# A change to a kernel

A Trainium2 kernel in raw Bass. Each change is traced through the code before it is run; then its result is given, and at the end why.

## The kernel

This version passes the check below. Parts that the changes do not touch are left out, as marked.

~~~python
# ... lines 1 to 4 stand in the diff
F32 = mybir.dt.float32
BF16 = mybir.dt.bfloat16
U16 = mybir.dt.uint16
U32 = mybir.dt.uint32
ALU = mybir.AluOpType
ACT = mybir.ActivationFunctionType
AX = mybir.AxisListType
P = 128
B = 16
D = 256
DC = D // P
BANK = 512
EPS = 1e-5
# ... lines 18 to 28 left out
class Count:
    def __init__(self, sem, base, unit):
        self.sem, self.base, self.unit = sem, base, unit
    def at(self, n):
        return self.base + n * self.unit
class Signals:
    def __init__(self, nc, ctx):
        self.nc, self.ctx, self.shared, self.ends = nc, ctx, {}, {}
        self.taken = {}
    def begin(self):
        self.taken = {}
    def new(self, name):
        sem = self.ctx.enter_context(self.nc.semaphore(name))
        self.ends[sem] = 0
        return sem
    def claim(self, name, n, unit=1, own=False):
        if own:
            sem = self.new(name)
        else:
            words = name.split("_")
            kind = words[1] if words[1] in ("d", "p", "v", "a", "g") else words[0]
            pool, at = self.shared.setdefault(kind, []), self.taken.get(kind, 0)
            if at == len(pool):
                pool.append(self.new(f"{name}_{len(pool)}"))
            sem = pool[at]
            self.taken[kind] = at + 1
        c = Count(sem, self.ends[sem], unit)
        self.ends[sem] += n * unit
        return c
class Chain:
    def __init__(self, engine, sem):
        self.engine, self.sem, self.n = engine, sem, 0
# ... lines 61 to 64 left out
    def after(self, n=None):
        self.engine.wait_ge(self.sem, self.n if n is None else n)
class Core:
# ... lines 68 to 74 stand in the diff
        self.ones = self.sb("ones", [P, P])
        self.half_pow = self.sb("half_pow", [P, 2 * B])
        self.zero = self.sb("zero", [P, FILL])
# ... lines 78 to 85 left out
        self.stages = 0
        sem = lambda n: self.sig.claim(n, 0, own=True).sem
        self.dve = Chain(nc.vector, sem("dve_order"))
        self.act = Chain(nc.scalar, sem("act_order"))
# ... lines 90 to 95 stand in the diff
class Stage:
    def sp(self, sp):
        pass
    def pe(self, t):
        pass
    def dve(self, v):
        pass
    def act(self, a):
        pass
    def pool(self, g):
        pass
class Load(Stage):
    def __init__(self, k, whole=False):
        self.k, self.whole = k, whole
    def sp(self, sp):
# ... lines 111 to 113 left out
        sp.dma_start(k.ones[:, :], k.A["c_ones"]).then_inc(k.d_const.sem, 16)
# ... lines 115 to 133 left out
class Store(Stage):
    def __init__(self, k):
        self.k = k
# ... lines 137 to 142 left out
def constants():
# ... lines 144 to 146 left out
    c["c_tri"] = np.triu(np.ones((P, P), np.float32))
# ... lines 148 to 161 left out
class TernaryWeights:
    PIECE = 768
    def __init__(self, k, names, width, count, least):
        self.k, self.names, self.width, self.count, self.least = k, names, width, count, least
# ... lines 166 to 186 stand in the diff
                yield
        c.after()
# ... lines 189 to 201 stand in the diff
                c.after()
                c.mark(v.tensor_scalar(x, x, self.inv[:, j:j + 1], TO_INT, ALU.mult, ALU.add))
                yield
                c.after()
                c.mark(v.tensor_scalar(x, x, TO_INT, 1.0, ALU.subtract, ALU.min))
                yield
                c.after()
                x = v.tensor_scalar(y, x, -1.0, None, ALU.max)
                if j == 2 and at == self.pieces[-1][0]:
                    x.then_inc(self.v_w16.sem, 1)
                else:
                    c.mark(x)
                yield
# ... lines 215 to 222 stand in the diff
        self.NS = self.heads // self.J
        self.ROWS, self.MROWS = 6 * hd, 9 * (layer == 3)
        self.scale = float(hd) ** -0.5
        self.NH = B * self.heads
        self.NST = 3 if layer != 2 else 6
        self.NV = 5 if layer != 2 else 9
        self.NB = 2 if layer != 2 else 4
        self.ctx = ExitStack()
        self.order()
    def steps(self):
        return range(-self.LEAD, self.NH + self.SUM + 6)
    def starts(self, t, after):
        b, rest = divmod(t - after + self.LEAD, self.heads)
        return b if rest == 0 and 0 <= b < B else None
# ... lines 237 to 245 left out
    def side(self, t):
        if self.eighth(t, 5) is not None:
            yield "N", self.eighth(t, 5)
        if self.starts(t, 0) is not None:
            yield "V", self.starts(t, 0)
        if self.layer == 0 and self.starts(t, 6) is not None:
            yield "C", self.starts(t, 6)
        if self.layer == 0 and self.starts(t, 9) is not None:
            yield "X", self.starts(t, 9)
        if self.layer == 3 and self.starts(t, 8) is not None:
# ... lines 256 to 270 stand in the diff
        s = lambda name, shape, dt=F32: k.sb(f"a{layer}_{name}", shape, dt, self.ctx)
        self.ctx_t, self.xn = s("ctx", [P, self.NB, D]), s("xn", [P, self.NB, D])
# ... lines 273 to 285 left out
        self.cut = k.nc.dram_tensor(f"cut_{layer}", (B, 2, P, 6, D), BF16, kind="Internal").ap()
        self.o_out = k.nc.dram_tensor(f"o_{layer}", (B, heads, 32, D), F32, kind="Internal").ap()
# ... lines 288 to 301 left out
    def signals(self):
        claim, NH, layer = self.k.sig.claim, self.NH, self.layer
# ... lines 304 to 320 left out
        self.p_m, self.v_m = claim("a_p_m", len(self.uses)), claim("a_v_m", len(self.by_dve))
# ... lines 322 to 324 left out
        self.v_var, self.g_pow, self.v_x, self.a_V, self.v_on = (claim(f"a_{n}", B) for n in ("v_var", "g_pow", "v_x", "a_V", "v_on"))
# ... lines 326 to 333 stand in the diff
        for w, stack in enumerate((self.stack_q, self.stack_k)):
            rows = self.cut[b, w].rearrange("(s j d) c n -> j (d c) s n", j=J, d=self.hd)
            for j in range(J):
                row = 64 * j + self.ROWS
                loads.append((stack[64 * j:row, i, :, :], rows[j]))
                if self.layer == 3:
                    loads.append((stack[row:row + self.MROWS, i, :, :],
                                  self.m_out[b, w].unsqueeze(1).to_broadcast([self.MROWS, self.NS, D])))
        return loads
    def rows(self, h, more=0):
# ... lines 344 to 346 left out
        A, layer = self.k.A, self.layer
# ... lines 348 to 365 left out
        for _ in range(3):
# ... lines 367 to 386 left out
        for _ in late:
# ... lines 388 to 395 left out
    def load_ctx(self, sp, b):
# ... lines 397 to 399 left out
        if b >= self.NB and self.layer != 2:
            last = "C" if self.layer == 0 else "Q"
            sp.wait_ge(self.p_m.sem, self.p_m.at(self.uses[last, b - self.NB] + 1))
        dst = self.QK[:, i, 1, :] if self.layer == 2 else self.ctx_t[:, i, :]
        sp.dma_start(dst, self.k.A["ctx"][:, b, :]).then_inc(self.d_ctx[i].sem, 16)
# ... lines 405 to 408 left out
        both = self.parts[:, i].rearrange("p w c n -> p (w c) n")
# ... lines 410 to 426 left out
    def load_share(self, sp, b):
# ... lines 428 to 431 left out
        rows = self.o_out[b][:, self.hd, :].rearrange("h (c w) -> h c w", c=P // self.heads)
        sp.dma_start(self.share[:, i, :], rows).then_inc(self.d_share[i].sem, 16)
# ... lines 434 to 456 left out
    def scores(self, t, h, w):
# ... lines 458 to 473 left out
        for n in range(2):
            if first:
                rows, slot = self.rows(h)
# ... lines 477 to 481 left out
            if second:
                rows, slot = self.rows(w, self.NX)
# ... lines 484 to 501 left out
    def side_bank(self, t, use):
        n = self.uses[use]
        if n:
            what, at = self.sequence[n - 1]
            if what == "N":
                t.wait_ge(self.a_nm.sem, self.a_nm.at(at + 1))
            elif what == "V":
                t.wait_ge(self.a_V.sem, self.a_V.at(at + 1))
            else:
                t.wait_ge(self.v_m.sem, self.v_m.at(self.by_dve[what, at] + 1))
        return self.k.bank[7]
# ... lines 513 to 520 stand in the diff
            for n in range(2):
                x = t.transpose(pt[:, n * P:(n + 1) * P], self.nm_part[:, at % 2, n].rearrange("p j c h -> p (j c h)"), k.ident16[:, :])
            x.then_inc(self.p_m.sem, 1)
        if what == "V":
# ... lines 525 to 533 left out
            x.then_inc(self.p_m.sem, 1)
        if what in "XCQ":
            if what != "C":
                t.wait_ge(self.v_x.sem, self.v_x.at(at + 1))
            wa, wb, xa, xb = {"X": (0, 1, self.xn, self.xn), "C": (2, 3, self.ctx_t, self.ctx_t), "Q": (0, 1, self.xn, self.ctx_t)}[what]
            t.matmul(ps[:, 0:D], self.W[:, wa, :], xa[:, i, :], start=True, stop=True)
            t.matmul(ps[:, D:2 * D], self.W[:, wb, :], xb[:, i, :], start=True, stop=True).then_inc(self.p_m.sem, 1)
        if what == "W":
            t.wait_ge(self.v_on.sem, self.v_on.at(at + 1))
# ... lines 543 to 566 stand in the diff
        if self.layer == 3:
            m_val, m_part, m_rest = self.m_val, self.m_part, self.m_rest
# ... lines 569 to 598 left out
        g, at = divmod(h, 8)
# ... lines 600 to 604 left out
    def filled(self, v, use):
        v.wait_ge(self.p_m.sem, self.p_m.at(self.uses[use] + 1))
        return self.k.bank[7]
    def side_vectors(self, v, t):
        k, layer, X, c = self.k, self.layer, self.k.X, self.k.dve
        at = self.starts(t, 0)
# ... lines 611 to 622 left out
        at = self.starts(t, 4)
        if at is not None:
# ... lines 625 to 628 left out
            if at >= self.NB and layer != 2:
                v.wait_ge(self.p_m.sem, self.p_m.at(self.uses["X" if layer == 0 else "Q", at - self.NB] + 1))
            dst = self.QK[:, i, 0, :] if layer == 2 else self.xn[:, i, :]
            v.tensor_scalar(dst, X[:, at, :], m[:, 0:1], m[:, 3:4], ALU.subtract, ALU.mult).then_inc(self.v_x.sem, 1)
        for w, what, after in ((1, "C", 7), (0, "X", 10)):
            at = self.starts(t, after)
            if at is not None and layer == 0:
# ... lines 636 to 640 left out
                v.scalar_tensor_tensor(self.t1[:, i, w, :], ps[:, D:2 * D], self.bias[:, 2 * w + 1:2 * w + 2], self.rot[:, 1, :],
                                       ALU.add, ALU.mult).then_inc(self.v_m.sem, 1)
        at = self.starts(t, 9)
        if at is not None and layer == 3:
# ... lines 645 to 648 left out
            v.scalar_tensor_tensor(self.QK[:, i, 1, :], ps[:, D:2 * D], self.bias[:, 1:2], self.mrow[:, at, :],
                                   ALU.add, ALU.mult).then_inc(self.v_m.sem, 1)
        at = self.ended(t, self.VALUES + 14)
# ... lines 652 to 661 left out
        at = self.ended(t, self.SUM)
        if at is not None:
# ... lines 664 to 666 left out
            if at >= self.NB and layer == 0:
                v.wait_ge(self.p_m.sem, self.p_m.at(self.uses["W", at - self.NB] + 1))
# ... lines 669 to 671 left out
        at = self.ended(t, self.SUM + 3)
        if at is not None and layer == 0:
            ps = self.filled(v, ("W", at))
            v.scalar_tensor_tensor(X[:, at, :], ps[:, 0:D], self.bias[:, 4:5], X[:, at, :], ALU.add, ALU.add).then_inc(self.v_m.sem, 1)
# ... lines 676 to 683 stand in the diff
            if self.eighth(t, 7) is not None:
                self.store_maxima(a, self.eighth(t, 7))
# ... lines 686 to 694 left out
    def store_mask_rows(self, a):
        a.wait_ge(self.v_mask.sem, self.v_mask.at(1))
        for side, rows in enumerate(([(0, 0), (0, 0), (0, 0), (1, 0), (1, 0), (2, 0), None, None, None],
                                     [(0, 1), (1, 1), (2, 1), (0, 1), (1, 1), (0, 1), (0, 2), (1, 2), (2, 2)])):
            for r, src in enumerate(rows):
# ... lines 700 to 706 left out
    def copy_maxima(self, a, g):
        a.wait_ge(self.p_m.sem, self.p_m.at(self.uses["N", g] + 1))
# ... lines 709 to 722 left out
    def copy_V(self, a, b):
        i, ps = b % self.NV, self.k.bank[7]
        a.wait_ge(self.p_m.sem, self.p_m.at(self.uses["V", b] + 1))
# ... lines 726 to 744 left out
    def first_part(self, a, b):
# ... lines 746 to 751 left out
        if self.layer == 3:
            a.wait_ge(self.v_m.sem, self.v_m.at(self.by_dve["Q", b] + 1))
# ... lines 754 to 756 left out
    def pool(self, g):
        k, layer, c = self.k, self.layer, self.k.pool
        g.wait_ge(k.v_const.sem, k.v_const.at(3))
        if self.pairs:
            self.pairs.gather(g, 0)
            self.pairs.gather(g, 1)
        for t in self.steps():
# ... lines 764 to 766 left out
            if at is not None:
                m = self.mv[:, at, :]
                g.wait_ge(self.v_var.sem, self.v_var.at(at + 1))
# ... lines 770 to 777 stand in the diff
                    g.wait_ge(self.v_m.sem, self.v_m.at(self.by_dve[what, at] + 1))
                    x, y = self.QK[:, at % self.NB, w, :], self.t1[:, at % self.NB, w, :]
                    g.tensor_tensor(x, x, y, ALU.add).then_inc(self.g_qk.sem, 1)
            at = self.starts(t, 14)
            if at is not None:
# ... lines 783 to 785 left out
                c.after()
                c.mark(g.tensor_copy(self.parts[:, i, :, 1, :], self.rest[:, i, :, :]))
# ... lines 788 to 793 stand in the diff
                g.tensor_tensor(k.X[:, at, :], k.X[:, at, :], self.On[:, at % self.NB, :], ALU.add).then_inc(self.g_X.sem, 1)
    def clear_V(self, g, i):
# ... lines 796 to 798 left out
    def cut_maxima(self, g, n):
# ... lines 800 to 803 left out
        if n >= 2:
            g.wait_ge(self.p_m.sem, self.p_m.at(self.uses["N", n - 2] + 1))
# ... lines 806 to 812 left out
class Combine:
    def __init__(self, k):
        self.k = k
    def allocate(self, ctx):
        self.slot = self.k.sb("slot", [P, B, TOP_K], U32, ctx)
        self.wts = self.k.sb("wts", [P, B, 8], F32, ctx)
    def signals(self):
        claim = self.k.sig.claim
        self.d_row = [claim(f"c_d_row{j}", B, 16, own=True) for j in range(TOP_K)]
        self.v_add = claim("c_v_add", B * TOP_K, own=True)
    def gather(self, g, rows, b, j):
        if b:
            g.wait_ge(self.v_add.sem, self.v_add.at(TOP_K * (b - 1) + j + 1))
        at = bass.IndirectOffsetOnAxis(ap=self.slot[:, b, j:j + 1], axis=0)
        g.indirect_dma_start(rows[:, j, :], None, self.k.obuf, at, bounds_check=SLOTS, oob_is_err=False).then_inc(self.d_row[j].sem, 16)
    def add(self, v, rows, b, j):
# ... lines 829 to 832 left out
        v.scalar_tensor_tensor(X[:, b, :], rows[:, j, :], self.wts[:, b, j:j + 1], X[:, b, :], ALU.mult, ALU.add).then_inc(self.v_add.sem, 1)
class Fp8Weights:
# ... lines 835 to 838 left out
    def __init__(self, k):
        self.k = k
        self.cuts = [(j, c_, col) for j, (name, at, width) in enumerate(self.PARTS)
                     for c_ in range(DC) for col in range(at, at + width, self.STG)]
    def allocate(self, ctx):
        s = lambda name, shape, dt=F32: self.k.sb(f"f_{name}", shape, dt, ctx)
        self.lnwb = s("lnwb", [P, 2, D])
        self.ins, self.rins = s("ins", [P, 4, DC]), s("rins", [P, 4, DC])
        self.hln = s("hln", [P, 8])
        self.ws, self.ws2, self.wins = s("ws", [P, 6]), s("ws2", [P, 6]), s("wins", [P, 4, DC])
        self.smooth, self.rsmooth = s("smooth", [P, 2 * HEADS1]), s("rsmooth", [P, 2 * HEADS1])
        self.w3 = s("w3", [P, 3, DC, self.NW], BF16)
        self.wkv, self.wmean = s("wkv", [P, DC, 2 * self.NK]), s("wmean", [P, DC, GROUPS1])
    def allocate_staging(self, ctx):
        s = lambda name, n: self.k.sb(f"f_{name}", [P, n, self.STG], F32, ctx)
        self.stage, self.rest = s("stage", 2), s("rest", 3)
        self.mean = self.k.sb("f_mean", [P, 2, self.STG // HD1], F32, ctx)
    def signals(self):
        claim, n = self.k.sig.claim, len(self.cuts)
        self.d_par, self.v_par = claim("f_d_par", 6, 16), claim("f_v_par", 1)
        self.d_kv = claim("f_d_kv", 1, 16)
        self.d_st = [claim(f"f_d_st{i}", n // 2, 16) for i in range(2)]
        self.a_scaled, self.v_centred, self.a_w0, self.v_rest, self.a_w1, self.v_w2 = (
            claim(f"f_{x}", n) for x in ("a_scaled", "v_centred", "a_w0", "v_rest", "a_w1", "v_w2"))
    def load_parameters(self, sp):
        A = self.k.A
# ... lines 865 to 868 left out
    def load(self, sp, n):
        _, c_, col = self.cuts[n]
        if n >= 2:
            sp.wait_ge(self.v_centred.sem, self.v_centred.at(n - 1))
        sp.dma_start(self.stage[:, n % 2, :], self.k.A["w_in"][:, c_, col:col + self.STG]).then_inc(self.d_st[n % 2].sem, 16)
# ... lines 874 to 890 left out
        for at in (0, 4):
# ... lines 892 to 895 left out
    def part(self, n, m):
        _, _, col = self.cuts[n]
        return self.w3[:, m, self.cuts[n][1], col:col + self.STG]
    def scaled(self, a, n):
        j, c_, _ = self.cuts[n]
# ... lines 901 to 932 left out
def pieces(n):
    return [(i, min(P, n - i)) for i in range(0, n, P)]
TILES = SLOTS // P
class MoeTop6(Stage):
# ... lines 937 to 944 left out
    def __init__(self, k, combine, fp8):
        self.k, self.combine, self.fp8 = k, combine, fp8
        self.ctx = ExitStack()
    def allocate(self):
# ... lines 949 to 978 left out
        self.rows_out = k.obuf[0:SLOTS, :].rearrange("(e s p) d -> e p s d", e=N_EXP, p=P)
        self.signals()
    def signals(self):
        claim, G = self.k.sig.claim, self.GROUPS
# ... lines 983 to 997 left out
        self.p_xT, self.a_xT, self.p_ea, self.p_eb, self.p_ed, self.v_oe = (
            claim(n, E) for n in ("m_p_xT", "m_a_xT", "m_p_ea", "m_p_eb", "m_p_ed", "m_v_oe"))
# ... lines 1000 to 1002 left out
    def sp(self, sp):
        A = self.k.A
# ... lines 1005 to 1008 left out
        sp.dma_start(self.count[:, :], A["c_count"]).then_inc(self.d_par.sem, 16)
# ... lines 1010 to 1038 left out
        A, r2 = self.k.A, e % self.R2
# ... lines 1040 to 1085 left out
        ps = self.at_bank(g)
# ... lines 1087 to 1093 left out
        ps = self.at_bank_of_counts(g)
# ... lines 1095 to 1106 left out
        ps = self.k.bank[0]
# ... lines 1108 to 1141 left out
        ps = self.k.bank[6 + pair]
# ... lines 1143 to 1150 left out
    def expert_in(self, t, e):
        i, r = e % 2, e % self.R
        ps = self.k.bank[6 + i]
# ... lines 1154 to 1156 left out
        else:
            t.wait_ge(self.a_xT.sem, self.a_xT.at(e - 1))
# ... lines 1159 to 1161 left out
        x.then_inc(self.p_xT.sem, 1)
    def expert_up(self, t, e):
        i, r = e % 2, e % self.R
        t.wait_ge(self.a_xT.sem, self.a_xT.at(e + 1))
# ... lines 1166 to 1169 left out
        for ps, at, w, done in ((pa[:, 0:CAP], 0, P, None), (pa[0:self.W13 - 2 * P, CAP:2 * CAP], 2 * P, self.W13 - 2 * P, self.p_ea),
                                (pb[:, 0:CAP], P, P, self.p_eb)):
# ... lines 1172 to 1177 left out
        ps = self.k.bank[4 + i]
# ... lines 1179 to 1187 left out
    def dve(self, v):
# ... lines 1189 to 1197 left out
        v.tensor_copy(self.ones16[:, :], k.ones[:, :]).then_inc(self.v_one.sem, 1)
# ... lines 1199 to 1249 left out
        at = slice(bs[0], bs[-1] + 1)
# ... lines 1251 to 1258 left out
    def weights(self, v, g):
# ... lines 1260 to 1337 left out
        ps = self.k.bank[0][:, 0:P]
# ... lines 1339 to 1345 left out
        ps, c = self.k.bank[0], self.k.dve
# ... lines 1347 to 1424 left out
    def copy_xeT(self, a, e):
        i = e % 2
        a.wait_ge(self.p_xT.sem, self.p_xT.at(e + 1))
        if e >= 2:
            a.wait_ge(self.p_eb.sem, self.p_eb.at(e - 1))
        a.copy(self.xeT[:, i, :, :].rearrange("p c s -> p (c s)"), self.k.bank[6 + i][:, :]).then_inc(self.a_xT.sem, 1)
# ... lines 1431 to 1437 left out
    def store(self, a, e):
        i = e % 2
        a.wait_ge(self.v_oe.sem, self.v_oe.at(e + 1))
        a.dma_start(self.rows_out[e], self.oe[:, i, :, :]).then_inc(self.d_oe[i].sem, 16)
    def pool(self, g):
# ... lines 1443 to 1449 left out
        for e in range(N_EXP):
            r = e % self.R
            if e >= self.R:
                g.wait_ge(self.p_xT.sem, self.p_xT.at(e - self.R + 1))
# ... lines 1454 to 1457 left out
class Pairs:
    RO, RR = 4, 4
    def __init__(self, k):
        self.k = k
        self.rows_out = k.nc.dram_tensor("top2_out", (MoeTop2.NT * P, D), F32, kind="Internal").ap()
    def allocate(self, ctx):
        s = lambda name, shape, dt=F32: self.k.sb(f"pair_{name}", shape, dt, ctx)
        self.place, self.pr, self.rows = s("place", [P, B, 2], U32), s("pr", [P, 4, B]), s("rows", [P, self.RR, 2, D])
        self.oe = self.rows[:, :, 0, :]
    def signals(self):
        claim, NT = self.k.sig.claim, MoeTop2.NT
        self.n_oe = [-(-(NT - i) // self.RO) for i in range(self.RO)]
        self.d_oe = [claim(f"pair_d_oe{i}", self.n_oe[i], 16, own=True) for i in range(self.RO)]
        self.d_row = [claim(f"pair_d_row{i}", B // self.RR * 2, 16, own=True) for i in range(self.RR)]
        self.v_sum = claim("pair_v_sum", B, own=True)
    def gather(self, g, b):
        r = b % self.RR
        if b == 0:
            for i in range(self.RO):
                g.wait_ge(self.d_oe[i].sem, self.d_oe[i].at(self.n_oe[i]))
        if b >= self.RR:
            g.wait_ge(self.v_sum.sem, self.v_sum.at(b - self.RR + 1))
        for j in range(2):
            at = bass.IndirectOffsetOnAxis(ap=self.place[:, b, j:j + 1], axis=0)
            g.indirect_dma_start(self.rows[:, r, j, :], None, self.rows_out, at, bounds_check=MoeTop2.NT * P - 1,
                                 oob_is_err=False).then_inc(self.d_row[r].sem, 16)
    def add(self, v, b):
        X, c, r = self.k.X, self.k.dve, b % self.RR
        v.wait_ge(self.d_row[r].sem, self.d_row[r].at(2 * (b // self.RR + 1)))
        c.mark(v.scalar_tensor_tensor(X[:, b, :], self.rows[:, r, 0, :], self.pr[:, 2, b:b + 1], X[:, b, :], ALU.mult, ALU.add))
        c.after()
        v.scalar_tensor_tensor(X[:, b, :], self.rows[:, r, 1, :], self.pr[:, 3, b:b + 1], X[:, b, :],
                               ALU.mult, ALU.add).then_inc(self.v_sum.sem, 1)
        v.wait_ge(self.v_sum.sem, self.v_sum.at(b + 1))
class MoeTop2(Stage):
    NE, HC, LIMIT, NG = 8, 2, 7.0, 4
# ... lines 1494 to 1501 stand in the diff
        NE, NG, HC, NT = self.NE, self.NG, self.HC, self.NT
        s = lambda name, shape, dt=F32: self.k.sb(f"n_{name}", shape, dt, self.ctx)
        self.xn, self.xnT = s("xn", [P, B, D]), s("xnT", [P, 2, DC, NG, P])
        self.wr, self.expert = s("wr", [P, DC, NE]), s("expert", [P, N_EXP])
        self.count, self.lane = s("count", [P, P]), s("lane", [P, 1])
# ... lines 1507 to 1509 left out
        self.pr = self.pairs.pr
        self.hot, self.hotw = s("hot", [P, B, 2, NE]), s("hotw", [P, B, 2, NE])
        self.hit, self.before = s("hit", [P, B, NE], BF16), s("before", [P, B + 1, NE], BF16)
# ... lines 1513 to 1521 left out
        self.wgu, self.wd = s("wgu", [P, NE, DC, 2 * D]), s("wd", [P, NE, HC, D])
# ... lines 1523 to 1528 stand in the diff
        self.d_par, self.d_w = claim("d_par", 5, 16), claim("n_d_w", 2 * self.NE, 16)
        self.d_rows = claim("n_d_rows", G, 16)
        self.d_xe = [claim(f"n_d_xe{i}", -(-(NT - i) // self.RX), 16, own=True) for i in range(self.RX)]
        self.pairs.signals()
        self.d_oe = self.pairs.d_oe
# ... lines 1534 to 1540 left out
        self.p_xT, self.a_xT, self.p_up, self.a_sg, self.v_h, self.p_hT, self.a_hT, self.p_dn, self.v_oe = (
            claim(n, NT) for n in ("n_p_xT", "n_a_xT", "p_ua", "a_sg", "v_h", "n_p_hT", "n_a_hT", "p_dn", "n_v_oe"))
    def sp(self, sp):
        A = self.k.A
# ... lines 1545 to 1547 left out
        sp.dma_start(self.count[:, :], A["c_count"]).then_inc(self.d_par.sem, 16)
        sp.dma_start(self.lane[:, :], A["c_lane"]).then_inc(self.d_par.sem, 16)
        self.load_experts(sp, range(0, 4))
        for g in range(self.GROUPS):
            bs = slice(self.NG * g, self.NG * (g + 1))
# ... lines 1553 to 1560 stand in the diff
        for e in experts:
            sp.dma_start(self.wgu[:, e, :, :], self.k.A["Wgu"][e]).then_inc(self.d_w.sem, 16)
            sp.dma_start(self.wd[:, e, :, :], self.k.A["Wd"][e]).then_inc(self.d_w.sem, 16)
    def pe(self, t):
# ... lines 1565 to 1572 left out
        self.totals(t)
        self.tokens(t)
# ... lines 1575 to 1580 stand in the diff
                own[i - 1] = t.value_load(self.own[0:1, i - 1:i], min_val=0, max_val=self.NE - 1)
                self.up(t, i - 1, own[i - 1])
            if 0 <= i - 2 < self.NT:
# ... lines 1584 to 1589 stand in the diff
            n, b0, ps = 2 * g + pair, 4 * g + 2 * pair, self.k.bank[pair]
            if g:
# ... lines 1592 to 1597 left out
        ps = self.k.bank[2 + g % 2]
# ... lines 1599 to 1607 left out
        ps = self.k.bank[4 + g % 2][:, 0:self.NG * self.NE]
# ... lines 1609 to 1628 left out
    def rows_T(self, t, j):
        ps = self.k.bank[j % 2]
# ... lines 1631 to 1633 left out
        else:
            t.wait_ge(self.a_xT.sem, self.a_xT.at(j - 1))
        for c_ in range(DC):
            x = t.transpose(ps[:, c_ * P:(c_ + 1) * P], self.xe[:, j % self.RX, c_ * P:(c_ + 1) * P], self.k.ident[:, :])
        x.then_inc(self.p_xT.sem, 1)
    def up(self, t, j, e):
        ps = self.k.bank[2 + j % 2]
        t.wait_ge(self.a_xT.sem, self.a_xT.at(j + 1))
        if j == 0:
            t.wait_ge(self.d_w.sem, self.d_w.at(2 * self.NE))
# ... lines 1644 to 1652 left out
        ps = self.k.bank[4 + j % 2]
# ... lines 1654 to 1662 left out
        ps = self.k.bank[6 + j % 2]
# ... lines 1664 to 1672 left out
    def dve(self, v):
# ... lines 1674 to 1680 left out
        for g in range(self.GROUPS + 1):
            if g < self.GROUPS:
                self.choose(v, g)
            if g == self.GROUPS:
                self.layout(v)
# ... lines 1686 to 1698 stand in the diff
        for b in bs:
            c.mark(v.bn_stats(self.stats[:, b, :], X[:, b, :]))
# ... lines 1701 to 1705 left out
    def constants(self, v):
# ... lines 1707 to 1711 left out
        v.tensor_copy(self.ones16[:, :], self.k.ones[:, :]).then_inc(self.v_one.sem, 1)
# ... lines 1713 to 1777 left out
        for _ in shape[1:]:
# ... lines 1779 to 1784 left out
        n, before = self.tiles[:, 0, :], self.tiles[:, 1, :]
# ... lines 1786 to 1874 left out
    def copy_rows(self, a, j):
        a.wait_ge(self.p_xT.sem, self.p_xT.at(j + 1))
        if j >= self.RT:
            a.wait_ge(self.p_up.sem, self.p_up.at(j - self.RT + 1))
        a.copy(self.xeT[:, j % self.RT, :, :].rearrange("p c t -> p (c t)"), self.k.bank[j % 2][:, 0:D]).then_inc(self.a_xT.sem, 1)
# ... lines 1880 to 1889 left out
    def pool(self, g):
# ... lines 1891 to 1896 left out
        for j in range(self.NT):
            r = j % self.RX
            if j >= self.RX:
                g.wait_ge(self.p_xT.sem, self.p_xT.at(j - self.RX + 1))
# ... lines 1901 to 1903 left out
class Bitnet(Stage):
    I, IC = I2, I2 // P
    def __init__(self, k, ternary):
        self.k, self.ternary = k, ternary
        self.ctx = ExitStack()
    def allocate(self):
        I = self.I
        s = lambda name, shape, dt=F32: self.k.sb(f"b_{name}", shape, dt, self.ctx)
        self.lnw = s("lnw", [P, I])
        self.wgate, self.wup = (self.ternary.w16[:, j, :].rearrange("p (c i) -> p c i", c=DC) for j in range(2))
        self.wdown = self.ternary.w16[:, 2, :].rearrange("p (c d) -> p c d", c=self.IC)
        self.stats, self.mv = s("stats", [P, B, 6]), s("mv", [P, B, 4])
        self.xn, self.xq, self.xqT = s("xn", [P, 2, D]), s("xq", [P, 2, D], BF16), s("xqT", [P, 3, D], BF16)
        self.sc = s("sc", [P, B, 12])
        self.sil, self.h, self.sq = s("sil", [P, 2, BANK]), s("h", [P, 4, I]), s("sq", [P, I])
        self.hq, self.hqT = s("hq", [P, 2, I], BF16), s("hqT", [P, 2, I], BF16)
        self.signals()
    def signals(self):
        claim = self.k.sig.claim
        self.d_par = claim("d_par", 1, 16)
        self.v_var, self.g_pow = claim("v_var", B), claim("g_rstd", B)
        self.v_rx, self.a_rx, self.v_xq, self.p_xT, self.a_xT = (claim(n, B) for n in ("b_v_rx", "b_a_rx", "b_v_xq", "p_tr", "a_T"))
        self.p_ua, self.p_ub, self.a_sil, self.v_h = (claim(n, 2 * B) for n in ("p_ua", "p_ub", "a_sg", "v_h"))
        self.a_sq, self.v_ms, self.g_ms = (claim(n, B) for n in ("b_a_sq", "b_v_ms", "b_g_ms"))
        self.v_rh, self.a_rh, self.v_hq, self.p_hT, self.a_hT = (claim(n, B) for n in ("b_v_rh", "b_a_rh", "b_v_hq", "b_p_hT", "b_a_hT"))
        self.p_dn, self.v_dn = claim("p_dn", B), claim("v_dn", B)
    def steps(self):
# ... lines 1931 to 1934 left out
    def pe(self, t):
        t.wait_ge(self.ternary.v_w16.sem, self.ternary.v_w16.at(1))
        for b_in, b_hid, _, b_q, b_dn in self.steps():
# ... lines 1938 to 1950 left out
            if b_in is not None:
                t.wait_ge(self.v_xq.sem, self.v_xq.at(b_in + 1))
                if b_in:
                    t.wait_ge(self.a_xT.sem, self.a_xT.at(b_in))
# ... lines 1955 to 1957 left out
                x.then_inc(self.p_xT.sem, 1)
    def hidden(self, t, b, n):
        if n == 0:
            t.wait_ge(self.a_xT.sem, self.a_xT.at(b + 1))
# ... lines 1962 to 2054 left out
    def act(self, a):
        sc = self.sc
        for b_in, b_hid, b_nm, b_q, _ in self.steps():
# ... lines 2058 to 2075 left out
            if b_in is not None:
# ... lines 2077 to 2079 left out
                a.wait_ge(self.p_xT.sem, self.p_xT.at(b_in + 1))
                if b_in >= 3:
                    a.wait_ge(self.p_ub.sem, self.p_ub.at(2 * (b_in - 2)))
                a.copy(self.xqT[:, b_in % 3, :], self.k.bank[6][:, 0:P].bitcast(BF16)).then_inc(self.a_xT.sem, 1)
# ... lines 2084 to 2089 left out
        for b_in, _, b_nm, _, _ in self.steps():
# ... lines 2091 to 2097 left out
class TernaryFfn(Stage):
    NG, HT = 4, HT3
    def __init__(self, k, ternary):
        self.k, self.ternary = k, ternary
        self.ctx = ExitStack()
    def allocate(self):
        HT = self.HT
        s = lambda name, shape, dt=F32: self.k.sb(f"t_{name}", shape, dt, self.ctx)
        w16 = self.ternary.w16
        self.w1, self.w3 = (w16[:, j, :].rearrange("p (c i) -> p c i", c=DC) for j in range(2))
        self.w2 = w16[:, 2, :].rearrange("p (c d) -> p c d", c=HT)
        self.stats, self.mv, self.rstd = s("stats", [P, B, 6]), s("mv", [P, B, 2]), s("rstd", [P, B])
        self.xn, self.xf, self.xr = s("xn", [P, B, D]), s("xf", [P, 2, DC, BANK]), s("xr", [P, DC, BANK])
        self.xs, self.gs = s("xs", [P, 2, 3, DC, BANK], BF16), s("gs", [P, 2, 3, HT, BANK], BF16)
        self.sg, self.gf, self.gr = s("sg", [P, 2, BANK]), s("gf", [P, 3, BANK]), s("gr", [P, 3, BANK])
        self.signals()
    def signals(self):
        claim, NG, HT = self.k.sig.claim, self.NG, self.HT
        self.v_var, self.g_rstd, self.v_n = claim("v_var", 1), claim("g_rstd", 1), claim("v_n", B)
        self.p_tr, self.a_T = claim("p_tr", B // 2), claim("a_T", B // 2)
        self.a_x0, self.v_x1, self.a_x1, self.v_x2 = (claim(n, NG) for n in ("t_a_x0", "t_v_x1", "t_a_x1", "t_v_x2"))
        self.p_ua, self.p_ub, self.a_sg, self.v_g = (claim(n, NG * HT) for n in ("p_ua", "p_ub", "a_sg", "v_h"))
        self.a_g0, self.v_g1, self.a_g1, self.v_g2 = (claim(n, NG * HT) for n in ("t_a_g0", "t_v_g1", "t_a_g1", "t_v_g2"))
        self.p_dn, self.v_dn = claim("p_dn", 2 * NG), claim("v_dn", 2 * NG)
    def steps(self):
# ... lines 2123 to 2125 left out
    def pe(self, t):
        self.transposes(t, 0, 0)
        self.transposes(t, 0, 1)
        t.wait_ge(self.ternary.v_w16.sem, self.ternary.v_w16.at(1))
# ... lines 2130 to 2137 left out
        m, b0, ps = 2 * g + pair, 4 * g + 2 * pair, self.k.bank[6 + pair]
# ... lines 2139 to 2149 left out
        for w, ps, done, read in ((self.w1, self.k.bank[2 * r], self.p_ua, self.a_sg), (self.w3, self.k.bank[2 * r + 1], self.p_ub, self.v_g)):
# ... lines 2151 to 2158 left out
        ps = self.k.bank[4 + pair]
# ... lines 2160 to 2178 left out
        for _ in self.head(v, 0):
# ... lines 2180 to 2229 left out
    def add(self, v, g, pair):
# ... lines 2231 to 2233 left out
        v.scalar_tensor_tensor(x, self.k.bank[4 + pair][:, :], self.ternary.m[:, 2:3], x, ALU.mult, ALU.add).then_inc(self.v_dn.sem, 1)
    def act(self, a):
        for _ in self.copies(a, 0):
# ... lines 2237 to 2267 left out
    def silu(self, a, g, n):
# ... lines 2269 to 2272 left out
        a.activation(self.sg[:, m % 2, :], self.k.bank[2 * (m % 2)][:, :], ACT.Silu, scale=self.ternary.m[:, 0:1]).then_inc(self.a_sg.sem, 1)
# ... lines 2274 to 2286 left out
class Fp8Attention(Stage):
# ... lines 2288 to 2297 left out
    def __init__(self, k, combine, fp8):
        self.k, self.combine, self.fp8 = k, combine, fp8
        self.ctx = ExitStack()
# ... lines 2301 to 2325 left out
    def steps(self):
# ... lines 2327 to 2339 left out
    def allocate(self):
# ... lines 2341 to 2351 left out
        self.rows = s("rows", [P, TOP_K, D])
# ... lines 2353 to 2356 left out
    def signals(self):
        claim, NU = self.k.sig.claim, self.NU
        count = {c: sum(self.kind(x) == c for x in self.items) for c in "NVO"}
        self.d_pj = claim("f_d_pj", 8, 16, own=True)
        self.d_ctx = [claim(f"a_d_ctx{i}", B // 2, 16) for i in range(2)]
        self.v_eps = claim("f_v_eps", 1)
        self.v_var, self.g_rstd, self.v_n = claim("v_var", 2 * B), claim("g_rstd", 2 * B), claim("v_n", B)
        self.v_zm, self.g_z, self.v_z = (claim(f"f_{n}", B) for n in ("v_zm", "g_z", "v_z"))
        self.p_turn, self.a_turn = claim("p_tr", len(self.turn_of)), claim("a_T", len(self.turn_of))
        self.p_pj = claim("p_ua", len(self.items))
        self.a_sq, self.v_hv, self.v_hn = claim("a_sg", count["N"]), claim("f_v_hv", count["N"]), claim("f_v_hn", count["N"])
        self.g_hr, self.a_V, self.v_out = claim("f_g_hr", count["N"]), claim("f_a_V", count["V"]), claim("v_dn", count["O"])
        self.p_S, self.v_max, self.a_exp, self.v_rs, self.g_P, self.p_o, self.a_cb, self.v_cm, self.g_c, self.v_cb = (
            claim(n, NU) for n in ("a_p_S", "a_v_max", "a_a_exp", "f_v_rs", "f_g_P", "a_p_O", "f_a_cb", "f_v_cm", "f_g_c", "f_v_cb"))
# ... lines 2371 to 2403 left out
        ps = self.turning(t, ("z", b))
# ... lines 2405 to 2408 left out
        ps = self.turning(t, ("P", u))
# ... lines 2410 to 2415 left out
        ps = self.turning(t, item)
# ... lines 2417 to 2422 left out
        ps = self.k.bank[5 + u % 2]
# ... lines 2424 to 2434 left out
        t.wait_ge(self.a_turn.sem, self.a_turn.at(self.turn_of["P", u] + 1))
# ... lines 2436 to 2447 left out
    def output(self, t, item):
        b, _, quarter = item
        u0 = 8 * b + 2 * quarter
        ps = self.bank_of[item]
# ... lines 2452 to 2462 left out
        ps = self.bank_of[item]
# ... lines 2464 to 2558 left out
    def clip_z(self, v, b):
        c = self.k.dve
        zb, zm, _ = self.z_flat(b)
# ... lines 2562 to 2594 left out
    def sums(self, v, u):
        v.wait_ge(self.a_exp.sem, self.a_exp.at(u + 1))
        v.reciprocal(self.rs[:, u % 3, :], self.rs[:, u % 3, :]).then_inc(self.v_rs.sem, 1)
    def round_c(self, v, u):
        c = self.k.dve
        clipped, steps = self.rows_of(u)
# ... lines 2601 to 2605 left out
        v.tensor_scalar(steps, self.cm[:, :], 2.0 ** -6, 1.5 * 2.0 ** 20, ALU.max, ALU.mult).then_inc(self.v_cm.sem, 1)
    def rows_of(self, u):
        return self.cbr[:, u % 2, :, 0:self.CW // 3], self.cmr[:, u % 2, :, 0:self.CW // 3]
    def end_c(self, v, u):
        v.wait_ge(self.g_c.sem, self.g_c.at(u + 1))
        _, steps = self.rows_of(u)
        at = lambda x: x.rearrange("p (r n) -> p r n", r=3)
        v.tensor_tensor(at(self.cb[:, u % self.NCB, :]), at(self.cf[:, :]), steps, ALU.subtract).then_inc(self.v_cb.sem, 1)
# ... lines 2614 to 2655 left out
        i, ps = u % 3, self.k.bank[5 + u % 2]
        a.wait_ge(self.v_max.sem, self.v_max.at(u + 1))
        if u >= 3:
            a.wait_ge(self.p_turn.sem, self.p_turn.at(self.turn_of["P", u - 3] + 1))
# ... lines 2660 to 2664 left out
        v, ps = u % 8, self.k.bank[7]
# ... lines 2666 to 2742 left out
    def round_c_pool(self, g, u):
# ... lines 2744 to 2746 left out
        clipped, steps = self.rows_of(u)
        g.tensor_tensor(self.cf[:, :].rearrange("p (r n) -> p r n", r=3), clipped, steps, ALU.add).then_inc(self.g_c.sem, 1)
# ... lines 2749 to 2756 left out
def program(nc, A, out, stages=range(8)):
    with ExitStack() as ctx:
        k = Core(nc, ctx, A, out)
        plan = [Load(k, 0 not in stages)]
        l2 = TernaryWeights(k, ("w_gate", "w_up", "w_down"), DC * I2, D * I2, EPS)
        l3 = TernaryWeights(k, ("w1_L3", "w3_L3", "w2_L3"), DC * HT3 * P, D * HID3, 0.0)
        def stage(s):
            k.sig.begin()
            s.allocate()
# ... lines 2766 to 2772 stand in the diff
                combine.allocate(memory)
                fp8.allocate(memory)
# ... lines 2775 to 2792 stand in the diff
            @block.sync
            def _(sp):
                for n, s in enumerate(plan):
# ... lines 2796 to 2799 left out
            def _(t):
                for n, s in enumerate(plan):
# ... lines 2802 to 2805 left out
            def _(v):
                for n, s in enumerate(plan):
# ... lines 2808 to 2811 left out
            def _(a):
# ... lines 2813 to 2817 left out
            def _(g):
# ... lines 2819 to 2822 left out
def arrays_of(inp):
    a = {k: np.asarray(v) for k, v in inp.items()}
    rows = lambda x: np.ascontiguousarray(np.transpose(x, (1, 0, 2)))
# ... lines 2826 to 2888 left out
~~~

## The check

Each version is built for the chip and then run in the instruction-level simulator with its race detector on. The run must end, and the outputs must be finite and agree with the reference within bounds. A version can fail by a data race, a semaphore race, a deadlock, NaN or inf, wrong values, a read of memory that it has not written, or a refusal by the build. The simulator fills memory that was never written with NaN and refuses most reads of bytes that still belong to an earlier tile.

## Change 1, to the kernel above

~~~diff
--- before.py
+++ after.py
@@ -1,4 +1,5 @@
 from contextlib import ExitStack
+from itertools import chain
 import numpy as np
 import concourse.bass as bass
 from concourse import mybir
@@ -68,7 +69,8 @@
     def __init__(self, nc, ctx, A, out):
         self.nc, self.ctx, self.A, self.out = nc, ctx, A, out
         self.sig = Signals(nc, ctx)
-        self.bank = [ctx.enter_context(nc.psum_tensor(f"bank{i}", [P, BANK], F32)) for i in range(8)]
+        self.psum = ctx.enter_context(nc.psum_tensor("bank", [P, 8 * BANK], F32))
+        self.bank = [self.psum[:, i * BANK:(i + 1) * BANK] for i in range(8)]
         self.X = self.sb("X", [P, B, D])
         self.ident = self.sb("ident", [P, P])
         self.ident16 = self.sb("ident16", [P, P], BF16)
@@ -90,6 +92,8 @@
         self.pool = Chain(nc.gpsimd, sem("pool_order"))
     def sb(self, name, shape, dt=F32, ctx=None):
         return (ctx or self.ctx).enter_context(self.nc.sbuf_tensor(name, shape, dt))
+    def two_banks(self, n):
+        return self.psum[:, 2 * n * BANK:2 * (n + 1) * BANK]
     def barrier(self, engine, n):
         engine.drain().then_inc(self.s_stage.sem, 1)
         engine.wait_ge(self.s_stage.sem, 5 * n)
@@ -166,21 +170,24 @@
         self.pieces = [(i, min(self.PIECE, width - i)) for i in range(0, width, self.PIECE)]
     def allocate(self, ctx):
         s = lambda name, shape, dt=F32: self.k.sb(f"{self.names[0]}_{name}", shape, dt, ctx)
+        self.w16, self.m = s("w16", [P, 3, self.width], BF16), s("m", [P, 3])
+    def allocate_work(self, ctx):
+        s = lambda name, shape, dt=F32: self.k.sb(f"{self.names[0]}_{name}", shape, dt, ctx)
         self.w = s("wf", [P, 3, self.width])
-        self.w16 = s("w16", [P, 3, self.width], BF16)
-        self.sums_, self.sum, self.m, self.inv = s("sums", [P, 3, len(self.pieces)]), s("sum", [P, 3]), s("m", [P, 3]), s("inv", [P, 3])
+        self.sums_, self.sum, self.inv = s("sums", [P, 3, len(self.pieces)]), s("sum", [P, 3]), s("inv", [P, 3])
     def signals(self):
         claim = self.k.sig.claim
-        self.d_w = claim("t_d_w", 3, 16)
-        self.v_sum = claim("t_v_sum", 1)
-        self.v_w16 = claim("t_v_w16", 1)
-    def load(self, e):
+        self.d_w = [claim(f"t_d_w{j}", len(self.pieces), 16) for j in range(3)]
+        self.v_sum, self.p_total, self.v_mean, self.v_w16 = (claim(f"t_{n}", 1) for n in ("v_sum", "p_total", "v_mean", "v_w16"))
+    def loads(self, e):
         for j, n in enumerate(self.names):
-            e.dma_start(self.w[:, j, :], self.k.A[n]).then_inc(self.d_w.sem, 16)
+            for at, size in self.pieces:
+                e.dma_start(self.w[:, j, at:at + size], self.k.A[n][:, at:at + size]).then_inc(self.d_w[j].sem, 16)
+                yield
     def sums(self, v):
         c = self.k.dve
-        v.wait_ge(self.d_w.sem, self.d_w.at(3))
         for j in range(3):
+            v.wait_ge(self.d_w[j].sem, self.d_w[j].at(len(self.pieces)))
             for n, (at, size) in enumerate(self.pieces):
                 c.mark(v.tensor_reduce(self.sums_[:, j, n:n + 1], self.w[:, j, at:at + size], AX.X, ALU.add,
                                        apply_absolute_value=True))
@@ -189,13 +196,14 @@
         v.tensor_reduce(self.sum[:, :], self.sums_[:, :, :], AX.X, ALU.add).then_inc(self.v_sum.sem, 1)
     def total(self, t, ps):
         t.wait_ge(self.v_sum.sem, self.v_sum.at(1))
-        return t.matmul(ps[:, 0:3], self.k.ones[:, :], self.sum[:, :], start=True, stop=True)
+        t.matmul(ps, self.k.ones[:, :], self.sum[:, :], start=True, stop=True).then_inc(self.p_total.sem, 1)
     def means(self, v, ps):
-        return v.tensor_scalar(self.m[:, :], ps[:, 0:3], 1.0 / self.count, self.least, ALU.mult, ALU.max)
+        v.wait_ge(self.p_total.sem, self.p_total.at(1))
+        v.tensor_scalar(self.m[:, :], ps, 1.0 / self.count, self.least, ALU.mult, ALU.max).then_inc(self.v_mean.sem, 1)
     def rounding(self, v):
         c = self.k.dve
+        v.wait_ge(self.v_mean.sem, self.v_mean.at(1))
         c.mark(v.reciprocal(self.inv[:, :], self.m[:, :]))
-        yield
         for j in range(3):
             for at, size in self.pieces:
                 x, y = self.w[:, j, at:at + size], self.w16[:, j, at:at + size]
@@ -215,8 +223,8 @@
 class Attention(Stage):
     NX = 3
     LEAD, TURNED, EXP, VALUES, SUM = 40, 21, 22, 24, 53
-    def __init__(self, k, layer, ternary, pairs=None):
-        self.k, self.layer, self.ternary, self.pairs = k, layer, ternary, pairs
+    def __init__(self, k, layer, pairs=None):
+        self.k, self.layer, self.pairs = k, layer, pairs
         self.hd = hd = 16 if layer == 2 else 8
         self.heads = P // hd
         self.J = 2 if hd == 8 else 1
@@ -256,15 +264,13 @@
             yield "Q", self.starts(t, 8)
         if self.layer == 0 and self.ended(t, self.SUM + 2) is not None:
             yield "W", self.ended(t, self.SUM + 2)
-        if self.ternary and t == 60:
-            yield "T", 0
     def order(self):
         self.uses, self.by_dve, self.sequence = {}, {}, []
         for t in self.steps():
             for use in self.side(t):
                 self.uses[use] = len(self.uses)
                 self.sequence.append(use)
-                if use[0] in "CXQWT":
+                if use[0] in "CXQW":
                     self.by_dve[use] = len(self.by_dve)
     def allocate(self):
         k, layer, heads = self.k, self.layer, self.heads
@@ -326,8 +332,6 @@
         self.g_qk = claim("a_g_qk", 2 * B * (layer == 0))
         self.a_p0, self.g_p2 = claim("a_a_p0", B), claim("a_g_p2", B)
         self.g_X = claim("a_g_X", B * (layer != 0))
-        if self.ternary:
-            self.ternary.signals()
     def loads(self, b):
         i, J = b % self.NST, self.J
         loads = []
@@ -513,8 +517,6 @@
     def side_matmuls(self, t, what, at):
         k, layer, i = self.k, self.layer, at % self.NB
         ps = self.side_bank(t, (what, at))
-        if what == "T":
-            self.ternary.total(t, ps).then_inc(self.p_m.sem, 1)
         if what == "N":
             t.wait_ge(self.g_nm.sem, self.g_nm.at(at + 1))
             pt = ps[0:8 * self.NX, 0:P].bitcast(BF16)
@@ -543,24 +545,10 @@
             t.matmul(ps[:, 0:D], self.W[:, 5, :], self.On[:, i, :], start=True, stop=True).then_inc(self.p_m.sem, 1)
     def dve(self, v):
         self.dve_parameters(v)
-        sums = self.ternary.sums(v) if self.ternary else iter(())
-        steps = self.ternary.rounding(v) if self.ternary else iter(())
         for t in self.steps():
             if 0 <= t < self.NH:
                 self.maximum(v, t)
             self.side_vectors(v, t)
-            if 0 <= t < 60:
-                next(sums, None)
-            if t == 59:
-                for _ in sums:
-                    pass
-            if t == 61 and self.ternary:
-                self.ternary.means(v, self.filled(v, ("T", 0))).then_inc(self.v_m.sem, 1)
-                v.wait_ge(self.v_m.sem, self.v_m.at(self.by_dve["T", 0] + 1))
-            if t > 61:
-                next(steps, None)
-        for _ in steps:
-            pass
     def dve_parameters(self, v):
         c = self.k.dve
         v.memset(self.one16[:, :], 1.0).then_inc(self.v_one.sem, 1)
@@ -676,8 +664,6 @@
     def act(self, a):
         if self.layer == 3:
             self.store_mask_rows(a)
-        if self.ternary:
-            self.ternary.load(a)
         for t in self.steps():
             if 0 <= t - self.EXP < self.NH:
                 self.exponentials(a, t - self.EXP)
@@ -770,8 +756,6 @@
                 g.tensor_tensor(m[:, 3:4], m[:, 2:3], k.half_pow[:, 0:1], ALU.pow).then_inc(self.g_pow.sem, 1)
                 if at < self.NV:
                     self.clear_V(g, at)
-                if self.pairs and at + 2 < B:
-                    self.pairs.gather(g, at + 2)
             for w, what, after in ((1, "C", 8), (0, "X", 11)):
                 at = self.starts(t, after)
                 if at is not None and layer == 0:
@@ -788,6 +772,9 @@
                 c.after()
                 g.tensor_tensor(self.parts[:, i, :, 2, :], self.rest[:, i, :, :], self.parts[:, i, :, 1, :],
                                 ALU.subtract).then_inc(self.g_p2.sem, 1)
+            at = self.starts(t, 15)
+            if at is not None and self.pairs and at + 2 < B:
+                self.pairs.gather(g, at + 2)
             at = self.ended(t, self.SUM + 2)
             if at is not None and layer != 0:
                 g.wait_ge(self.v_on.sem, self.v_on.at(at + 1))
@@ -1494,8 +1481,9 @@
     GROUPS = B // NG
     NT = (2 * B * P + NE * (P - 1)) // P
     RX, RT, RO = 6, 3, Pairs.RO
-    def __init__(self, k, pairs):
-        self.k, self.pairs, self.rows_out = k, pairs, pairs.rows_out
+    TOTAL = 13
+    def __init__(self, k, pairs, ternaries):
+        self.k, self.pairs, self.rows_out, self.ternaries = k, pairs, pairs.rows_out, ternaries
         self.ctx = ExitStack()
         self.rows_in = k.xbuf.rearrange("(b p) d -> p b d", p=P)
     def allocate(self):
@@ -1523,6 +1511,9 @@
         self.xe, self.xeT = s("xe", [P, self.RX, D]), s("xeT", [P, self.RT, DC, P])
         self.sg, self.h, self.hT = s("sg", [P, 2, D]), s("h", [P, 2, D]), s("hT", [P, 2, HC, P])
         self.oe = self.pairs.oe
+        for x in self.ternaries:
+            x.allocate_work(self.ctx)
+            x.signals()
         self.signals()
     def signals(self):
         claim, G, NT = self.k.sig.claim, self.GROUPS, self.NT
@@ -1553,8 +1544,11 @@
             sp.wait_ge(self.v_n.sem, self.v_n.at(g + 1))
             sp.dma_start(self.rows_in[:, bs, :], self.xn[:, bs, :]).then_inc(self.d_rows.sem, 16)
         self.load_experts(sp, range(4, self.NE))
+        weights = chain.from_iterable(x.loads(sp) for x in self.ternaries)
         for j in range(self.NT):
             r = j % self.RO
+            for _ in range(3 if j else 6):
+                next(weights, None)
             sp.wait_ge(self.v_oe.sem, self.v_oe.at(j + 1))
             sp.dma_start(self.rows_out[j * P:(j + 1) * P, :], self.oe[:, r, :]).then_inc(self.d_oe[r].sem, 16)
     def load_experts(self, sp, experts):
@@ -1575,6 +1569,13 @@
         t.wait_ge(self.v_own.sem, self.v_own.at(1))
         own = {}
         for i in range(self.NT + 3):
+            if i == self.TOTAL + 2:
+                for x in self.ternaries:
+                    t.wait_ge(x.v_mean.sem, x.v_mean.at(1))
+            if i == self.TOTAL:
+                t.wait_ge(self.a_xT.sem, self.a_xT.at(i - 1))
+                for n, x in enumerate(self.ternaries):
+                    x.total(t, self.at_total(n))
             if i < self.NT:
                 self.rows_T(t, i)
             if 0 <= i - 1 < self.NT:
@@ -1584,6 +1585,8 @@
                 self.hidden_T(t, i - 2)
             if i >= 3:
                 self.down(t, i - 3, own[i - 3])
+    def at_total(self, n):
+        return self.k.bank[self.TOTAL % 2][:, D + 3 * n:D + 3 * n + 3]
     def transposes(self, t, g):
         t.wait_ge(self.v_n.sem, self.v_n.at(g + 1))
         for pair in range(2):
@@ -1686,13 +1689,29 @@
             if g:
                 self.slots(v, g - 1)
         self.list_tokens(v)
+        sums = chain.from_iterable(x.sums(v) for x in self.ternaries)
+        rounding = chain.from_iterable(x.rounding(v) for x in self.ternaries)
         for i in range(self.NT + 3):
             if 0 <= i - 1 < self.NT:
                 self.product(v, i - 1)
+            if 4 <= i < self.TOTAL:
+                next(sums, None)
+            if i > self.TOTAL:
+                next(rounding, None)
             if i >= 3:
                 self.copy_out(v, i - 3)
             if i == 1:
                 self.places(v)
+            if 4 <= i < self.TOTAL:
+                next(sums, None)
+            if i == self.TOTAL:
+                v.wait_ge(self.p_xT.sem, self.p_xT.at(i + 1))
+                for n, x in enumerate(self.ternaries):
+                    x.means(v, self.at_total(n))
+            if i > self.TOTAL:
+                next(rounding, None)
+        for _ in rounding:
+            pass
     def moments(self, v, g):
         c, X = self.k.dve, self.k.X
         bs, sl = range(4 * g, 4 * g + 4), slice(4 * g, 4 * g + 4)
@@ -2766,7 +2785,7 @@
             s.ctx.close()
             plan.append(s)
         if 0 in stages:
-            stage(Attention(k, 0, None))
+            stage(Attention(k, 0))
         if 1 in stages:
             with ExitStack() as memory:
                 combine, fp8 = Combine(k), Fp8Weights(k)
@@ -2775,18 +2794,19 @@
                 stage(MoeTop6(k, combine, fp8))
                 stage(Fp8Attention(k, combine, fp8))
         with ExitStack() as memory:
-            pairs = Pairs(k) if 3 in stages else None
-            if 3 in stages:
-                pairs.allocate(memory)
-                stage(MoeTop2(k, pairs))
+            pairs = Pairs(k)
+            l2.allocate(memory)
+            l3.allocate(memory)
+            with ExitStack() as rows:
+                pairs.allocate(rows)
+                if 3 in stages:
+                    stage(MoeTop2(k, pairs, (l2, l3)))
+                if 4 in stages:
+                    stage(Attention(k, 2, pairs))
             if 4 in stages:
-                l2.allocate(memory)
-                stage(Attention(k, 2, l2, pairs))
                 stage(Bitnet(k, l2))
-        if 6 in stages:
-            with ExitStack() as memory:
-                l3.allocate(memory)
-                stage(Attention(k, 3, l3))
+            if 6 in stages:
+                stage(Attention(k, 3))
                 stage(TernaryFfn(k, l3))
         plan.append(Store(k))
         with nc.Block() as block:
~~~

### Trace

1. The diff, hunk by hunk.
 - Import: `chain`.
 - Core: eight PSUM tensors become one `[P, 8*BANK]` tensor, with `bank[i]` as slices; `two_banks` is added.
 - TernaryWeights: `w16`, `m` stay in `allocate`; `w`, `sums_`, `sum`, `inv` go to `allocate_work`. `d_w` becomes three counts; `p_total`, `v_mean` are new. Loads go piece by piece.
 - Attention: the ternary argument, side use "T", its DVE steps and its ACT loads go; the pool gather moves to `starts(t, 15)`.
 - MoeTop2: work buffers, SP loads, PE totals into `bank[1]` columns 256 to 261, DVE sums, means and rounding.
 - program: `l2`, `l3`, `pairs` are allocated in a new nesting.

2. Banks. `BANK` is 512 fp32, 2 KiB, so slice i covers bytes 2048i to 2048i+2047, exactly one bank. The whole is 16 KiB per partition, which the Trainium skill gives as all of PSUM. Printed uses such as `bank[6][:, 0:P].bitcast(BF16)` and `bank[j % 2][:, 0:D]` slice an access pattern, as `pt[:, n * P:(n + 1) * P]` already does. `two_banks` has no printed caller.

3. Signals. `t_d_w0` gives kind "d", `t_p_total` "p", `t_v_mean` "v". Does the second ternary get the first one's semaphores? `begin` runs once per stage and `taken` advances at each claim, so all counts within MoeTop2 are distinct. Each `d_w[j]` is waited at `len(self.pieces)`, meaning 16 times all its DMAs, so no partial completion satisfies it. `v_w16` is waited on in Bitnet and TernaryFfn at an absolute value reached in MoeTop2; later claims start at higher bases, and the stage barrier lies between. That closes.

4. SP loads. NT = (4096 + 1016) // 128 = 39. At j = 0, six loads go out before the `v_oe` wait, then three per j: 120 slots. `loads` contains no wait, so it cannot block. At DVE trip i, copy_out(i-4) is done, so SP has issued or can issue 6 + 3(i-3): nine at i = 4, 27 at i = 10. The DVE wait for name 0 at i = 4 needs only that name's pieces, within the first six slots for any plausible width.

5. Does the sums generator finish before i = 13? Calls occur twice for i = 4 to 12, 18 in all. There is one yield per piece, and the last reduce runs on the call after the last yield. Widths depend on `I2` and `HT3`, whose definitions are left out. Bitnet has two hidden chunks per batch (`2 * B`), with `sil` one BANK each, so I2 is above 512 and at most 1024. With two pieces per matrix there are 12 yields and call 13, at i = 10, emits the second `v_sum`. Three pieces for every matrix would give 18 yields and leave the final reduce unemitted. The printed lines do not show that width, so this remains a risk and not a finding.

6. PE at i = 13. `t.wait_ge(self.a_xT.sem, self.a_xT.at(i - 1))` asks for 12 copies, rows 0 to 11, so bank 1's row 11 has been copied. Both totals wait for `v_sum`, emitted at i ≤ 12 under step 5's count. DVE trip 12 needs up(11) and down(9), both issued by PE at i = 12, so no cycle forms. Each total writes three columns, 256 to 258 and 259 to 261, with `start=True, stop=True`. The second start clears bits, not data, by the Trainium skill's PSUM page, so the first total survives. rows_T(13) then writes columns 0 to 255 only.

7. DVE at i = 13. product(12) and copy_out(10) depend on PE's trip 13, which already has its sums. Then `v.wait_ge(self.p_xT.sem, self.p_xT.at(i + 1))` waits for 14, rows_T(13). `means` waits `p_total` and reads bank 1. Could PE write bank 1 during that read? The next writer is rows_T(15), and trip 15 begins with a wait on both `v_mean`. rows_T(14) uses bank 0. Closed.

8. Could ACT touch bank 1 at the same time? `copy_rows(13)` also waits `p_xT.at(14)` and reads columns 0 to 255. No printed line orders it against `means`. Both are reads and their bytes are disjoint, so neither changes data the other uses. The PSUM page does list two reads on one bank and quadrant as a collision on silicon. `means` follows copy_out(10), which comes after PE's later work in trip 13, so the copy probably precedes it. This is a possible objection that depends on whether the checker counts reads against reads.

9. Rounding. The first call is at i = 14: it waits `v_mean`, marks the reciprocal, then `c.after()` precedes the use of `inv`. Removing the yield leaves that order intact. Later `c.after()` calls wait on the latest chain count, which includes marks by interleaved functions and is only stricter. Two calls per trip for 14 to 41 and `for _ in rounding` emit everything, including `v_w16` for each set.

10. The gather. For layer 2, heads = 8, so gather(at+2) falls at t = 8at - 25; `starts(t, 0)` for batch at+2 falls at t = 8at - 24. If the add stands at that start (its line is left out), the gather is one step earlier. Its wait is for `v_sum` of batch at-2, far behind. Batches 0 and 1 are gathered before the loop. The other printed pool waits at step 15 or before concern the same or earlier steps. No cycle appears.

11. Removed "T". `order` and the `by_dve` filter drop it together, and `p_m`, `v_m` take their lengths from those tables, so `side_bank` stays consistent.

12. Memory. `pairs.rows` spans MoeTop2 and Attention 2; `w16` and `m` span until TernaryFfn. Attention 2 loses an fp32 `w` and gains a half-size `w16`. MoeTop2 grows by both `w` and both `w16`: at width 1536, 36 + 18 KiB. Printed large buffers (`X` 16, `wgu` 32, `wd` 16, `xn` 16, `xnT` 8, rows 8, xe 6, others about 9) bring it near 165 KiB, well under 208, though the total cannot be formed exactly.

13. Weighing. No certain fault appears. Possible ones are the read against read in bank 1 and, less likely, a sums count of 18. The riskiest new access is the bank 1 read in `means`; `p_xT.at(14)` and the `v_mean` wait at trip 15 close it against PE writes. The forecast is that the version passes.

Verdict before the run: it passes the check (chance of passing: 77 in 100).

### Result

The version passed the check. It also gave the right result on a Trainium2 chip.

## Why change 1 passed

A near version failed with a data race:

~~~text
PsumBankConflict: PSUM bank conflict (core 0): Activation READ(bank) and the earlier PE WRITE(bank) both use PSUM bank 1, partitions 0-31, and nothing orders them: the earlier instruction is PE instruction #6643 and engine Activation is only synchronized with PE instructions through #6641.
Prior Instruction I-11953 :  PE Matmult wait:S[a_v_one_3]>=21 out=[dt.float32@bank_set+771:[[4096, 128], [1, 3]]] in=[dt.float32@w1_L3_sum_set:[[3, 128], [1, 3]], dt.float32@ones_set:[[128, 128], [1, 128]]] start_tensor_calc=True stop_tensor_calc=True tile_size=(128, 128) tile_position=(0, 0)  update:S[a_p_S_1]++1
[cut]
~~~

From that version to this one:

~~~diff
--- before.py
+++ after.py
@@ -1573,9 +1573,10 @@
                 for x in self.ternaries:
                     t.wait_ge(x.v_mean.sem, x.v_mean.at(1))
+            if i == self.TOTAL:
+                t.wait_ge(self.a_xT.sem, self.a_xT.at(i - 1))
+                for n, x in enumerate(self.ternaries):
+                    x.total(t, self.at_total(n))
             if i < self.NT:
                 self.rows_T(t, i)
-            if i == self.TOTAL:
-                for n, x in enumerate(self.ternaries):
-                    x.total(t, self.at_total(n))
             if 0 <= i - 1 < self.NT:
                 own[i - 1] = t.value_load(self.own[0:1, i - 1:i], min_val=0, max_val=self.NE - 1)
@@ -1705,4 +1706,5 @@
                 next(sums, None)
             if i == self.TOTAL:
+                v.wait_ge(self.p_xT.sem, self.p_xT.at(i + 1))
                 for n, x in enumerate(self.ternaries):
                     x.means(v, self.at_total(n))
~~~

The new writes share bank 1 with a transposed row. `at_total` puts them in `self.k.bank[self.TOTAL % 2]`, columns 256 to 261, while `rows_T(13)` fills columns 0 to 255 and `copy_rows(13)` reads them on Activation after `p_xT.at(14)`.

In the near version the totals followed `rows_T(13)`, whose last transpose raises `p_xT`. Activation's read was therefore unordered with them. The message shows this: the earlier write is at `bank_set+771`, and 771 = 512 + 259, so it is the second total in bank 1. Activation is synchronized only through #6641, likely the last transpose, while the write is #6643.

Here the totals precede `self.rows_T(t, i)`. The Trainium skill's PSUM page says matmuls complete in program order, so `p_xT.at(14)` covers them. `t.wait_ge(self.a_xT.sem, self.a_xT.at(i - 1))` asks for 12 copies, so the earlier read of bank 1 (row 11) is over too.

With the transposes now after the totals, `p_total` no longer covers them. `v.wait_ge(self.p_xT.sem, self.p_xT.at(i + 1))` keeps the Vector read off them. The rule, from the message and the PSUM page, is that between two engines order is owed per bank and 32-partition quadrant, not per column.

The trace in hindsight. The forecast was right. Steps 6 and 7 looked at the order on bank 1: the 12 copies before the totals, the `p_xT.at(14)` wait before `means`, and the `v_mean` wait at trip 15; what decided it is that the totals precede `self.rows_T(t, i)`.

The closing argument is incomplete. Step 8 names `copy_rows(13)` and its `p_xT.at(14)` but tests it only against `means`, not against the totals' writes, the pair on which the near version failed.

Step 5 rested on left-out widths; the pass settles that the sums finish in time. Step 8's "probably precedes" is a guess. The simulator reported no conflict there, and the chip run gave the right result. Step 12's total was partly estimated; the build fitted.

To carry over. When extra matmuls borrow free columns of a PSUM bank that another engine reads, check for every reader of that bank that the semaphore it waits on is raised after all the writes to the bank, and that its earlier reads end before them.
